# A change to a kernel

A Trainium2 kernel in raw Bass. Each change is traced through the code before it is run; then its result is given, and at the end why.

## The inputs

From the reference program:

~~~python
kernel_name = 'mk_recurrent_d1_jaxref_r4_19575c'
_drawn_inputs = setup_inputs
def setup_inputs(seed: int=0):
    np.random.seed(seed)
    _w = jnp.asarray
    def _L0_attn_setup():
        import jax, jax.numpy as jnp
        import numpy as np
        def soft_clamp(x, lo, hi, sharpness):
            c = (hi + lo) / 2.0
            r = (hi - lo) / 2.0
            xn = (x - c) / (r + 1e-08)
            return jnp.tanh(xn * sharpness) / sharpness * r + c
        key = jax.random.key(seed)
        ks = jax.random.split(key, 7)
        B, L, D, N = (2, 512, 256, 16)
        x = jax.random.normal(ks[0], (B, L, D), dtype=jnp.float32)
        Wdt = jax.random.normal(ks[1], (D, D), dtype=jnp.float32) * 0.02
        bdt = jnp.full((D,), -2.0, dtype=jnp.float32)
        WB = jax.random.normal(ks[2], (N, D), dtype=jnp.float32) * (1.0 / np.sqrt(D))
        WC = jax.random.normal(ks[3], (N, D), dtype=jnp.float32) * (1.0 / np.sqrt(D))
        A_log = jax.random.normal(ks[4], (D, N), dtype=jnp.float32) * 0.1
        Dp = jnp.full((D,), 0.1, dtype=jnp.float32)
        return {'x': x, 'Wdt': Wdt, 'bdt': bdt, 'WB': WB, 'WC': WC, 'A_log': A_log, 'Dp': Dp}
    _L0_attn_in = _L0_attn_setup()
    def _L0_ffn_setup():
        import jax, jax.numpy as jnp
        import numpy as np
        import math
        N_EXP = 8
        TOP_K = 2
        CAPACITY_FACTOR = 1.25
        def _capacity(num_tokens):
            cap = math.floor(TOP_K * CAPACITY_FACTOR * num_tokens / N_EXP)
            cap += cap % 2
            return int(cap)
        key = jax.random.key(seed)
        k1, k2, k3, k4 = jax.random.split(key, 4)
        B, C, d = (4, 256, 256)
        x = jax.random.normal(k1, (B, C, d), dtype=jnp.float32)
        w_g = jax.random.normal(k2, (d, N_EXP), dtype=jnp.float32) * 0.02
        c_fc = jax.random.normal(k3, (N_EXP, d, 4 * d), dtype=jnp.float32) * 0.02
        c_proj = jax.random.normal(k4, (N_EXP, 4 * d, d), dtype=jnp.float32) * 0.02
        return {'x': x, 'w_g': w_g, 'c_fc': c_fc, 'c_proj': c_proj}
    _L0_ffn_in = _L0_ffn_setup()
    _d = {'L0_attn_x': _L0_attn_in['x'], 'L0_attn_Wdt': _L0_attn_in['Wdt'], 'L0_attn_bdt': _L0_attn_in['bdt'], 'L0_attn_WB': _L0_attn_in['WB'], 'L0_attn_WC': _L0_attn_in['WC'], 'L0_attn_A_log': _L0_attn_in['A_log'], 'L0_attn_Dp': _L0_attn_in['Dp'], 'L0_ffn_w_g': _L0_ffn_in['w_g'], 'L0_ffn_c_fc': _L0_ffn_in['c_fc'], 'L0_ffn_c_proj': _L0_ffn_in['c_proj']}
    _x0 = _d['L0_attn_x']
    _d['L0_attn_x'] = jax.random.normal(jax.random.fold_in(jax.random.key(seed), 1), (4, 1024, 256), dtype=_x0.dtype)
    del _x0
    return _d
def setup_inputs(seed=0):
    import zlib
    import numpy as np
    out = dict(_drawn_inputs(seed))
    spreads = {'L0_attn_bdt': (-2.0, 0.6), 'L0_attn_Dp': (0.10000000149011612, 0.6)}
    factors = {'L0_attn_Wdt': 8.0, 'L0_attn_A_log': 8.0}
    for name, (base, spread) in spreads.items():
        noise = np.random.default_rng([zlib.crc32(name.encode()), seed]).standard_normal(out[name].shape)
        drawn = base * np.exp(spread * noise) if base else spread * noise
        out[name] = jnp.asarray(drawn.astype(out[name].dtype))
    for name, factor in factors.items():
        out[name] = (out[name] * factor).astype(out[name].dtype)
    return out
~~~

## The kernel

This version passes the check below. Parts that the changes do not touch are left out, as marked.

~~~python
from contextlib import ExitStack
import concourse.bass as bass
from concourse import mybir
NB, NT, D, NS = 4, 1024, 256, 16
NE, CAP, FF = 8, 1280, 1024
P = 128
DH = D // P
TOK = NB * NT
TILES = TOK // P
CH = NT // P
HALF = 64
NHALF = NT // HALF
BLK = 16
NBLK = NT // BLK
BPB = P // BLK
QUAD = 4
QPB = BLK // QUAD
RING = 2 * BLK
# ... lines 19 to 27 stand in the diff
DT_LO, DT_HI, SHARP = 0.001, 0.1, 0.5
DT_C, DT_R = (DT_HI + DT_LO) / 2, (DT_HI - DT_LO) / 2
# ... lines 30 to 36 stand in the diff
    ctx = ExitStack()
    with ctx:
        def sb(name, shape, dt=f32):
# ... lines 40 to 47 stand in the diff
        ident = sb("ident", [P, P])
        ones = sb("ones", [P, P])
        bsum = sb("bsum", [P, P])
        winmask = sb("winmask", [P, 8])
        zeros = sb("zeros", [P, 2 * D])
# ... lines 53 to 55 left out
        a16 = sb("a16", [P, DH * NS])
        be = sb("be", [P, NT, 2])
        ccol = sb("ccol", [P, BLK + NT])
# ... lines 59 to 66 stand in the diff
        def take(n):
            at[0] += n
            assert at[0] <= ARENA, at[0]
            return arena[:, at[0] - n:at[0]]
        SD = NB * DH * HALF
        tanhb = take(2 * P * HALF).rearrange("p (f s t) -> p f s t", f=2, t=HALF)
        stage = take(2 * 2 * SD).rearrange("p (f w s) -> p f w s", f=2, w=2)
        da = take(RING * P).rearrange("p (t d) -> p t d", d=P)
        ur = take(RING * P).rearrange("p (t d) -> p t d", d=P)
        hr = take(RING * P).rearrange("p (t d) -> p t d", d=P)
        win = take(BLK * NG * WIN).rearrange("p (t c g) -> p t c g", g=NG, c=WIN)
        xt = take(DH * TS).rearrange("p (k s) -> p k s", k=DH)
# ... lines 79 to 86 stand in the diff
        vv = take(P)
        junk = take(2 * P).rearrange("p (f d) -> p f d", f=2)
# ... lines 89 to 96 left out
        at2 = [0]
        def lay(n):
            at2[0] += n
            assert at2[0] <= ARENA, at2[0]
            return arena[:, at2[0] - n:at2[0]]
        xnat = lay(TILES * D).rearrange("p (b i d) -> p b i d", b=NB, i=CH)
        xnT = lay(CH * DH * NB * P).rearrange("p (i k b t) -> p i k b t", i=CH, k=DH, b=NB)
        spl = lay(CH * DH * NB * P).rearrange("p (i k m) -> p i k m", i=CH, k=DH)
# ... lines 105 to 111 stand in the diff
        wdt_sb = lay(DH * D).rearrange("p (k m) -> p k m", k=DH)
        wb_sb = lay(DH * 32).rearrange("p (k m) -> p k m", k=DH)
        wc_sb = lay(DH * 32).rearrange("p (k m) -> p k m", k=DH)
# ... lines 115 to 119 left out
        JT = TILES
# ... lines 121 to 130 left out
        keepm = lay(NE * 2 * JT).rearrange("p (e k j) -> p e k j", e=NE, k=2)
        lows = lay(P)
        top = lay(2 * JT).rearrange("p (k j) -> p k j", k=2)
# ... lines 134 to 145 stand in the diff
            assert at3[0] <= ARENA, at3[0]
            return arena[:, at3[0] - n:at3[0]]
        GR = 4
        xl = end(2 * GR * D).rearrange("p (f g d) -> p f g d", f=2, g=GR)
        yl = end(2 * GR * D).rearrange("p (f g d) -> p f g d", f=2, g=GR)
        g0 = end(2 * GR * D).rearrange("p (f g d) -> p f g d", f=2, g=GR)
        g1 = end(2 * GR * D).rearrange("p (f g d) -> p f g d", f=2, g=GR)
# ... lines 153 to 155 left out
        ps = [ctx.enter_context(nc.psum_tensor(f"ps{i}", [P, 512], f32)) for i in range(8)]
        ld_x = [sem(f"ld_x{k}") for k in range(CH)]
        ld_w = sem("ld_w")
        ld_v = sem("ld_v")
        memz = sem("memz")
        padz = sem("padz")
# ... lines 162 to 165 left out
        xn_ready = sem("xn_ready")
# ... lines 167 to 172 left out
        sp_ready = sem("sp_ready")
# ... lines 174 to 184 left out
        dxn_ready = sem("dxn_ready")
        dx_done = [sem(f"dx_done{k}") for k in range(2)]
        lg_ps = sem("lg_ps")
        rt_in = sem("rt_in")
# ... lines 189 to 191 left out
        gap_exp = sem("gap_exp")
        route_ready = sem("route_ready")
# ... lines 194 to 200 stand in the diff
        h_ready = sem("h_ready")
        q_ready = sem("q_ready")
# ... lines 203 to 206 left out
        ta_ps = sem("ta_ps")
# ... lines 208 to 211 left out
        tanh_done = sem("tanh_done")
        stage_in = sem("stage_in")
# ... lines 214 to 219 left out
        decay_ready = sem("decay_ready")
        y_out = sem("y_out")
        dx_in = sem("dx_in")
        xrow_in = sem("xrow_in")
        xt_tp = sem("xt_tp")
        xt_in = sem("xt_in")
        mm1_ps = sem("mm1_ps")
        gelu_done = sem("gelu_done")
        mm2_ps = sem("mm2_ps")
        ye_sb = sem("ye_sb")
        ye_out = sem("ye_out")
        wf_in = sem("wf_in")
        wp_in = sem("wp_in")
        fin_x = [sem(f"fin_x{k}") for k in range(2)]
        fin_y = [sem(f"fin_y{k}") for k in range(2)]
        fin_g = [sem(f"fin_g{k}") for k in range(2)]
        f_half = sem("f_half")
        f_ready = sem("f_ready")
# ... lines 238 to 246 left out
        for i in range(TPE):
            work += [("up", i, j, 4) for j in range(FC // 2)] + [("turn", i, 0, 1)] + [("down", i, c, 8) for c in range(2)]
        total = sum(w[3] for w in work)
        by_quad, n = [[] for _ in range(P // QUAD)], 0
# ... lines 251 to 256 stand in the diff
            for i in range(CH):
                sp.dma_start(xnat[:, :, i, :], xn_tok[:, :, i, :]).then_inc(ld_x[i], 16)
            sp.dma_start(wdt_sb, wdtT.rearrange("(k p) m -> p k m", p=P)).then_inc(ld_w, 16)
            sp.dma_start(wb_sb, wb.rearrange("(k p) m -> p k m", p=P)).then_inc(ld_w, 16)
            sp.dma_start(wc_sb, wc.rearrange("(k p) m -> p k m", p=P)).then_inc(ld_w, 16)
            sp.dma_start(wg_sb, w_g.rearrange("(k p) m -> p k m", p=P)).then_inc(ld_w, 16)
# ... lines 263 to 274 stand in the diff
                sp.wait_ge(fst_ready, i + 1)
                for h in range(2):
                    sp.dma_start(feed[2 * i + h, :, 0, :].rearrange("p (g t) -> p g t", t=HALF),
                                 dtc[:, i % 2].rearrange("p (g h t) -> p h g t", h=2, t=HALF)[:, h]).then_inc(fst_done[i % 2], 16)
                sp.dma_start(feed[2 * i:2 * i + 2, :, 1, :].rearrange("h p s -> p h s"),
                             dxc[:, i % 2].rearrange("p (h s) -> p h s", h=2)).then_inc(fst_done[i % 2], 16)
            sp.dma_start(feed[NHALF, :, 0, :], dtc[:, 1, 0:SD]).then_inc(fst_done[0], 16)
            sp.dma_start(feed[NHALF, :, 1, :], dxc[:, 1, 0:SD]).then_inc(fst_done[0], 16)
            sp.wait_ge(fst_done[0], 48 * CH // 2 + 32)
            sp.wait_ge(fst_done[1], 48 * CH // 2)
# ... lines 285 to 317 stand in the diff
                        sp.wait_ge(tanh_done, m * 2 + f + 1)
# ... lines 319 to 329 stand in the diff
            sp.wait_ge(decay_ready, NHALF + 1)
            sp.wait_ge(ta_ps, NT // QUAD + 1)
            sp.wait_ge(y_out, 16 * (NBLK + 2) + 1)
            for i in range(CH):
                if i >= 2:
# ... lines 335 to 340 stand in the diff
            sp.wait_ge(o_ready, CH)
# ... lines 342 to 349 stand in the diff
            n = [0]
            def made(ins):
                n[0] += 1
                ins.then_inc(consts, 1)
            g.memset(zeros[:, :], 0.0).then_inc(memz, 1)
# ... lines 355 to 360 left out
            made(g.memset(dtbias[:, :], -DT_C * SHARP / (DT_R + 1e-8)))
            made(g.memset(lows, 1.0))
# ... lines 363 to 369 stand in the diff
            pk = pick[:, :, :].rearrange("p t (g n) -> p t g n", g=NG)
            made(g.affine_select(out=pk, in_=pk, compare_op=ALU.not_equal, fill=1.0, base=0,
                                 pattern=[[-NG, BLK], [-1, NG], [0, NS]], channel_multiplier=1))
            q4 = bsum[:, :].rearrange("p (b c) -> p b c", b=NB)
            made(g.affine_select(out=q4, in_=q4, compare_op=ALU.is_ge, fill=0.0, base=0,
                                 pattern=[[-32, NB], [0, 32]], channel_multiplier=1))
# ... lines 376 to 387 left out
            for i in range(CH + 3):
# ... lines 389 to 391 left out
                if i >= 3:
# ... lines 393 to 414 stand in the diff
                pool.wait_ge(m_ready, count)
                g.tensor_tensor(sv[:, slot, 1:2], mx, neghalf[:, 0:1], ALU.pow).then_inc(s_ready, 1)
            def windows(half, ccols, count, blk):
                pool.wait_ge(s_ready, count)
                g.tensor_tensor(cs, ccols, sv[:, half * BLK:(half + 1) * BLK, 1], ALU.mult).then_inc(cs_ready, 1)
                pool.wait_ge(cs_ready, blk)
# ... lines 421 to 445 stand in the diff
            links = [0]
# ... lines 447 to 488 left out
            v.tensor_scalar(a16[:, :], alog, -1.0 / 16.0, None, ALU.mult).then_inc(a_ready, 1)
            hops = [0]
            def hop(ins):
                hops[0] += 1
                ins.then_inc(rt_chain, 1)
# ... lines 494 to 500 stand in the diff
                hop(v.tensor_reduce(out=top[:, k, :], in_=cur.rearrange("p e j -> p j e"), axis=AX.X, op=ALU.max))
                hop(v.tensor_tensor(tmp, cur, top[:, k, :].unsqueeze(1).broadcast_to([P, NE, JT]), ALU.is_equal))
# ... lines 503 to 517 left out
            hop(v.tensor_tensor(inc, inc, tot, ALU.subtract))
            hop(v.tensor_tensor(inc, inc, ps[7][:, :].rearrange("p (e k j) -> p e k j", e=NE, k=2), ALU.add))
# ... lines 520 to 534 stand in the diff
                v.tensor_copy(dsb, ps[5][:, P:2 * P]).then_inc(e_chain, 1)
                dve.wait_ge(e_chain, i + 1)
                v.scalar_tensor_tensor(be[:, cols, 1], ps[5][:, 0:P], 1.0 / CLAMP ** 2, dsb, ALU.mult, ALU.mult).then_inc(e_used, 1)
            dve.wait_ge(bc_sb, CH)
            for i in range(CH):
# ... lines 540 to 547 left out
                v.tensor_tensor(dxc[:, i % 2].rearrange("p (t b k) -> p k b t", b=NB, k=DH),
                                dtc[:, i % 2].rearrange("p (k b t) -> p k b t", k=DH, b=NB), xnT[:, i], ALU.mult).then_inc(fst_ready, 1)
# ... lines 550 to 556 stand in the diff
            dve.wait_ge(loop_go, 5)
            for s_, c_ in ((T_ready, BLK), (v_ready, BLK), (ac_ready, BLK), (m_ready, BLK), (h_ready, BLK), (q_ready, BLK)):
                dve.sem_inc(s_, c_)
# ... lines 560 to 595 left out
            def last_product(i):
# ... lines 597 to 600 left out
                v.tensor_tensor(sl[:, f], sl[:, f], yl[:, f], ALU.mult).then_inc(f_mul, 1)
                dve.wait_ge(f_mul, i + 1)
                if i >= 2:
                    dve.wait_ge(o_out[f], 16 * (i // 2))
# ... lines 605 to 611 stand in the diff
                    v.tensor_scalar(fm[:, f, b, :], g0[:, f, b, :], wsel[:, 0, b * CH + i:b * CH + i + 1], None,
                                    ALU.mult).then_inc(f_half, 1)
                for b in range(NB):
                    dve.wait_ge(f_half, NB * i + b + 1)
                    v.scalar_tensor_tensor(fm[:, f, b, :], g1[:, f, b, :], wsel[:, 1, b * CH + i:b * CH + i + 1],
                                           fm[:, f, b, :], ALU.mult, ALU.add).then_inc(f_ready, 1)
# ... lines 618 to 621 left out
        def _(act):
# ... lines 623 to 629 left out
            act.wait_ge(consts, CONSTS)
            a.activation(alog, alog, ACT.Tanh, scale=0.1).then_inc(a_tanh, 1)
# ... lines 632 to 637 stand in the diff
                    last = a.activation(xnT[:, i, k].rearrange("p b t -> p (b t)"), ps[TURN_BANKS[i % 2][k]][:, :], ACT.Copy)
                last.then_inc(xt_sb, 1)
            turned(0)
            for i in range(CH):
# ... lines 642 to 646 left out
                for k in range(DH):
                    a.activation(rel[:, i % 2, k, :], ps[2 + k][:, :], ACT.Relu, bias=bdt_sb[:, k:k + 1])
                    last = a.activation(spl[:, i, k, :], ps[2 + k][:, :], ACT.Abs, bias=bdt_sb[:, k:k + 1])
                last.then_inc(z_used, 1)
                act.wait_ge(z_used, i + 1)
                link(a.activation(spl[:, i], spl[:, i], ACT.Exp, scale=-1.0))
                a.activation(spl[:, i], spl[:, i], ACT.Ln, bias=1.0).then_inc(sp_half, 1)
# ... lines 654 to 659 stand in the diff
                if i + 2 < CH:
                    soft_clamp(i + 2)
                if i == 0:
# ... lines 663 to 672 stand in the diff
            act.sem_inc(da_done, 2)
# ... lines 674 to 702 stand in the diff
                a.activation(ysb, ps[3][:, 0:P], ACT.Copy).then_inc(y_sb, 1)
            with act.Fori(0, CH) as m:
                for g in range(BPB):
# ... lines 706 to 709 left out
                    for q in range(QPB):
# ... lines 711 to 724 left out
                        for kind, i, j, _ in by_quad[g * QPB + q]:
                            if kind == "up":
                                if j == 0:
                                    act.wait_ge(mm2_ps, m * (TPE * 2) + (i * 2 + 1))
                                act.wait_ge(mm1_ps, m * (TPE * FC // 2) + (i * FC // 2 + j + 2))
                                a.activation(hid[:, 2 * j:2 * j + 2, :].rearrange("p c s -> p (c s)"), ps[4 + j % 2][:, :],
                                             ACT.Gelu).then_inc(gelu_done, 1)
                            elif kind == "turn":
                                act.wait_ge(xt_tp, m * TPE + (i + 2))
# ... lines 734 to 740 stand in the diff
                        if g % 4 == 0 and q == 0:
                            act.wait_ge(stage_in, m * 32 + (16 * (f + 2)))
                            act.wait_ge(ta_ps, m * (P // QUAD) + (f * (HALF // QUAD) + 1))
                        last = tanh_ops(1 - f, 2 * (QPB * (g % 4) + q), 2)
# ... lines 745 to 757 left out
        def _(pe):
# ... lines 759 to 770 left out
            for i in range(CH):
# ... lines 772 to 789 left out
                for b in range(NB):
                    j = b * CH + i
                    for k in range(DH):
                        last = t.matmul(ps[6][:, j * NE:(j + 1) * NE], xnT[:, i, k, b, :], wg_sb[:, k, :],
                                        start=k == 0, stop=k == DH - 1)
                if i == CH - 1:
                    last.then_inc(lg_ps, 1)
            pe.wait_ge(rt_in, 1)
# ... lines 798 to 803 stand in the diff
                    pe.wait_ge(e_used, i)
                for b in range(NB):
                    for k in range(DH):
                        t.matmul(ps[5][32 * b:32 * b + 32, 0:P], ones[:, 0:32], sq[:, k, b * P:(b + 1) * P],
# ... lines 808 to 813 stand in the diff
            pe.sem_inc(mm1_ps, 1)
            pe.sem_inc(mm2_ps, 1)
            pe.sem_inc(y_done, 1)
            pe.sem_inc(ta_ps, 1)
            def turn_rows(n):
                for k in range(DH):
# ... lines 820 to 832 stand in the diff
                pe.wait_ge(dx_in, (n + 1) * 16)
                t.matmul(ps[3][:, 0:P], ident[:, :], dxt, start=True, stop=False)
                for j in range(BLK):
                    last = t.matmul(ps[3][:, 0:P], win[:, j, BLK - 1 - j:2 * BLK - 1 - j, :].rearrange("p c g -> p (c g)"), hr[:, half * BLK + j, :],
# ... lines 837 to 839 left out
            with pe.Fori(0, CH) as m:
                for g in range(BPB):
# ... lines 842 to 845 left out
                    for q in range(QPB):
# ... lines 847 to 858 left out
                        for kind, i, j, _ in by_quad[g * QPB + q]:
                            if kind == "up":
# ... lines 861 to 864 left out
                                pe.wait_ge(gelu_done, m * (TPE * FC // 2) + (i * FC // 2 + j + 1))
                                for c in range(2):
                                    for k in range(DH):
                                        last = t.matmul(ps[4 + j % 2][:, c * TS:(c + 1) * TS],
                                                        wf[:, k, (2 * j + c) * P:(2 * j + c + 1) * P], xt[:, k, :],
# ... lines 870 to 876 stand in the diff
                                    if i == 0:
                                        pe.wait_ge(wp_in, m * 16 + 16)
                                    pe.wait_ge(gelu_done, m * (TPE * FC // 2) + ((i + 1) * FC // 2 + 2))
                                    pe.wait_ge(ye_sb, m * TPE + (i + 1))
                                for k in range(FC):
                                    last = t.matmul(ps[7][:, j * D:(j + 1) * D], hid[:, k, j * P:(j + 1) * P], wp[:, k, :],
# ... lines 883 to 923 left out
~~~

## The check

Each version is built for the chip and then run in the instruction-level simulator with its race detector on. The run must end, and the outputs must be finite and agree with the reference within bounds. A version can fail by a data race, a semaphore race, a deadlock, NaN or inf, wrong values, a read of memory that it has not written, or a refusal by the build. The simulator fills memory that was never written with NaN and refuses most reads of bytes that still belong to an earlier tile.

## Change 1, to the kernel above

~~~diff
--- before.py
+++ after.py
@@ -19,9 +19,8 @@
 SLOTS = NE * CAP
 TS = 256
 TPE = CAP // TS
-PADROWS = 2 * TS
-TRASH = SLOTS + PADROWS
-XE_ROWS = TRASH + 2 * TOK
+SC = SLOTS // P
+EC = CAP // P
 YPAD = 2 * BLK
 FC = FF // P
 CLAMP = 20.0
@@ -30,7 +29,7 @@
 WIN = 2 * BLK - 1
 NG = NB * DH
 TURN_BANKS = ((0, 1), (5, 7))
-CONSTS = 20
+CONSTS = 22
 def build(nc, x, wdtT, bdt, wb, wc, a_log, dpar, w_g, c_fc, c_proj, out):
     f32, bf16, i32 = mybir.dt.float32, mybir.dt.bfloat16, mybir.dt.int32
     ALU, ACT, AX = mybir.AluOpType, mybir.ActivationFunctionType, mybir.AxisListType
@@ -40,8 +39,8 @@
             return ctx.enter_context(nc.sbuf_tensor(name, shape, dt))
         def sem(name):
             return ctx.enter_context(nc.semaphore(name))
-        xe = nc.dram_tensor("xe", (XE_ROWS, D), f32, kind="Internal").ap()
-        ye = nc.dram_tensor("ye", (SLOTS, D), f32, kind="Internal").ap()
+        xnd = nc.dram_tensor("xnd", (TOK + P, D), f32, kind="Internal").ap()
+        moe = nc.dram_tensor("moe", (2 * TOK + P, D), f32, kind="Internal").ap()
         feed = nc.dram_tensor("feed", (NHALF + 1, P, 2, NB * DH * HALF), f32, kind="Internal").ap()
         dx = nc.dram_tensor("dx", (NT + YPAD, NB, D), f32, kind="Internal").ap()
         ys = nc.dram_tensor("ys", (NT + YPAD, NB, D), f32, kind="Internal").ap()
@@ -59,8 +58,10 @@
         mv = sb("mv", [P, TILES, 2])
         rstd = sb("rstd", [P, TILES])
         wsel = sb("wsel", [P, 2, TILES])
-        src_i = sb("src_i", [P, 2, TILES], i32)
-        dst_i = sb("dst_i", [P, 2, TILES], i32)
+        slot_src = sb("slot_src", [P, SC + EC], i32)
+        slot_dst = sb("slot_dst", [P, SC], i32)
+        src_now = sb("src_now", [P, EC], i32)
+        dst_now = sb("dst_now", [P, EC], i32)
         ARENA = 40704
         arena = sb("arena", [P, ARENA])
         at = [0]
@@ -79,8 +80,8 @@
         hid = take(FC * TS).rearrange("p (k s) -> p k s", k=FC)
         xrow = take(2 * D).rearrange("p (c d) -> p c d", c=2)
         yrow = take(2 * D).rearrange("p (c d) -> p c d", c=2)
-        wf = sb("wf", [P, DH, FF])
-        wp = sb("wp", [P, FC, D])
+        wf = sb("wf", [P, DH, FF])[:, :, :]
+        wp = sb("wp", [P, FC, D])[:, :, :]
         ysb = take(P)
         xin = take(P)
         dxt = take(P)
@@ -105,7 +106,7 @@
         rel = lay(2 * DH * NB * P).rearrange("p (f k m) -> p f k m", f=2, k=DH)
         dtc = lay(2 * 2 * SD).rearrange("p (f s) -> p f s", f=2)
         dxc = lay(2 * 2 * SD).rearrange("p (f s) -> p f s", f=2)
-        sq = lay(DH * NB * P).rearrange("p (k m) -> p k m", k=DH)
+        sq = rel[:, 0]
         sqb = lay(P)
         dsb = lay(P)
         dxn = lay(2 * NB * D).rearrange("p (f b d) -> p f b d", f=2, b=NB)
@@ -134,12 +135,25 @@
         eix = lay(2 * JT).rearrange("p (k j) -> p k j", k=2)
         rank = lay(2 * JT).rearrange("p (k j) -> p k j", k=2)
         keep = lay(2 * JT).rearrange("p (k j) -> p k j", k=2)
-        row = lay(2 * JT).rearrange("p (k j) -> p k j", k=2)
-        trash = lay(2 * JT).rearrange("p (k j) -> p k j", k=2)
-        trash_i = lay(2 * JT).bitcast(i32).rearrange("p (k j) -> p k j", k=2)
+        lo = lay(2 * JT).rearrange("p (k j) -> p k j", k=2)
+        hi = lay(2 * JT).rearrange("p (k j) -> p k j", k=2)
+        rank_i = lay(2 * JT).bitcast(i32).rearrange("p (k j) -> p k j", k=2)
+        lo_i = lay(2 * JT).bitcast(i32).rearrange("p (k j) -> p k j", k=2)
+        hi_i = lay(2 * JT).bitcast(i32).rearrange("p (k j) -> p k j", k=2)
+        rowid = lay(2 * JT).rearrange("p (k j) -> p k j", k=2)
+        rowid_i = lay(2 * JT).bitcast(i32).rearrange("p (k j) -> p k j", k=2)
+        cols_i = lay(P).bitcast(i32)
+        cols = lay(P)
+        pcol = lay(1)
+        acc = lay(SC)
+        free = lay(SC)
+        dt0 = lay(SD)
+        lohot = wp.rearrange("p k d -> p (k d)").rearrange("p (f n c) -> p f n c", f=2, n=8)
+        wflat = wf.rearrange("p k d -> p (k d)")
+        hihot = wflat[:, 0:8 * SC].rearrange("p (n c) -> p n c", n=8)
+        hirow = wflat[:, 8 * SC:24 * SC].rearrange("p (f n c) -> p f n c", f=2, n=8)
         pw = lay(4 * JT).rearrange("p (k j) -> p k j", k=4)
         alog = lay(DH * NS)
-        prologue_words = at2[0]
         at3 = [0]
         def end(n):
             at3[0] += n
@@ -194,7 +208,14 @@
         a_tanh = sem("a_tanh")
         a_exp = sem("a_exp")
         a_ready = sem("a_ready")
-        scat_done = sem("scat_done")
+        xn_out = sem("xn_out")
+        lo_ready = sem("lo_ready")
+        hi_half = sem("hi_half")
+        hi_ready = sem("hi_ready")
+        hot_used = sem("hot_used")
+        slots_ready = sem("slots_ready")
+        dt0_ready = sem("dt0_ready")
+        rows_staged = sem("rows_staged")
         loop_go = sem("loop_go")
         init_win = sem("init_win")
         T_ready = sem("T_ready")
@@ -251,6 +272,16 @@
         for w in work:
             by_quad[min(P // QUAD - 1, (n + w[3] // 2) * (P // QUAD) // total)].append(w)
             n += w[3]
+        at_step = {}
+        for qd, items in enumerate(by_quad):
+            for kind, i, j, _ in items:
+                if kind == "turn" or (kind == "down" and j == 1):
+                    for c in range(2):
+                        k = qd * QUAD - BLK + 2 * QUAD
+                        while k in at_step:
+                            k += 1
+                        at_step[k] = (kind, i, c)
+        assert min(at_step) >= 0 and max(at_step) < P, at_step
         block = ctx.enter_context(nc.Block())
         @block.sync
         def _(sp):
@@ -263,12 +294,9 @@
             sp.dma_start(bdt_sb, bdt.rearrange("(k p) -> p k", p=P), allow_slow_non_contiguous=True).then_inc(ld_v, 16)
             sp.dma_start(alog.rearrange("p (k n) -> p k n", k=DH), a_log.rearrange("(k p) n -> p k n", p=P)).then_inc(ld_v, 16)
             sp.dma_start(dpb, dpar.rearrange("(a d) -> a d", a=1).broadcast_to([P, D])).then_inc(ld_v, 16)
-            sp.wait_ge(memz, 1)
-            sp.dma_start(xe[0:TRASH, :].rearrange("(r p) d -> p r d", p=P),
-                         zeros[:, 0:D].unsqueeze(1).broadcast_to([P, TRASH // P, D])).then_inc(padz, 16)
-            for b in range(NB):
-                sp.dma_start(dx[0:YPAD, b, :], zeros[0:YPAD, 0:D]).then_inc(padz, 16)
-            for i in range(CH):
+            for i in range(CH):
+                sp.wait_ge(xn_ready, i + 1)
+                sp.dma_start(xnd[0:TOK, :].rearrange("(b i p) d -> p b i d", p=P, i=CH)[:, :, i, :], xnat[:, :, i, :]).then_inc(xn_out, 16)
                 sp.wait_ge(dxn_ready, i + 1)
                 sp.dma_start(dx_tok[:, i], dxn[:, i % 2]).then_inc(dx_done[i % 2], 16)
             for i in range(CH):
@@ -285,33 +313,21 @@
             for k in range(2):
                 sp.wait_ge(dx_done[k], 16 * CH // 2)
             sp.sem_inc(loop_go, 1)
+            sp.wait_ge(padz, 16 * (NB + 3))
             sp.wait_ge(loop_go, 5)
             sp.sem_inc(y_out, 1)
-            sp.sem_inc(ye_out, 1)
             sp.dma_start(stage[:, 0, :, :], feed[0]).then_inc(stage_in, 16)
-            sp.dma_start(xrow, xe[0:TS, :].rearrange("(c p) d -> p c d", p=P)).then_inc(xrow_in, 16)
-            sp.wait_ge(xt_tp, 1)
-            sp.dma_start(xrow, xe[TS:2 * TS, :].rearrange("(c p) d -> p c d", p=P)).then_inc(xrow_in, 16)
             def load_dx(n, at):
                 sp.wait_ge(y_done, n + 1)
                 sp.dma_start(dxt, dx[at, :, :].rearrange("t b (k d) -> (t b k) d", k=DH)).then_inc(dx_in, 16)
             def store_y(n, at):
                 sp.wait_ge(y_sb, n + 1)
                 sp.dma_start(ys[at, :, :].rearrange("t b (k d) -> (t b k) d", k=DH), ysb).then_inc(y_out, 16)
-            def experts_rows(m, kind, i, j):
-                if kind == "turn":
-                    sp.wait_ge(xt_tp, m * TPE + i + 2)
-                    sp.dma_start(xrow, xe[bass.ds(m * CAP + (i + 2) * TS, TS), :]
-                                 .rearrange("(c p) d -> p c d", p=P)).then_inc(xrow_in, 16)
-                if kind == "down" and j == 1:
-                    sp.wait_ge(ye_sb, m * TPE + i + 2)
-                    sp.dma_start(ye[bass.ds(m * CAP + i * TS, TS), :]
-                                 .rearrange("(c p) d -> p c d", p=P), yrow).then_inc(ye_out, 16)
             with sp.Fori(0, CH) as m:
                 sp.wait_ge(mm1_ps, m * (TPE * FC // 2) + 1)
-                sp.dma_start(wf[:, :, :], c_fc[bass.ds(m, 1), :, :].rearrange("e (k p) f -> p (e k) f", p=P)).then_inc(wf_in, 16)
+                sp.dma_start(wf, c_fc[bass.ds(m, 1), :, :].rearrange("e (k p) f -> p (e k) f", p=P)).then_inc(wf_in, 16)
                 sp.wait_ge(mm2_ps, m * (TPE * 2) + 1)
-                sp.dma_start(wp[:, :, :], c_proj[bass.ds(m, 1), :, :].rearrange("e (k p) d -> p (e k) d", p=P)).then_inc(wp_in, 16)
+                sp.dma_start(wp, c_proj[bass.ds(m, 1), :, :].rearrange("e (k p) d -> p (e k) d", p=P)).then_inc(wp_in, 16)
                 for g in range(BPB):
                     if g % 4 == 0:
                         f = g // 4
@@ -319,11 +335,7 @@
                         sp.dma_start(stage[:, 1 - f, :, :].rearrange("p w s -> p (w s)"),
                                      feed[bass.ds(m * 2 + f + 1, 1), :, :, :].rearrange("h p w s -> p (h w s)")).then_inc(stage_in, 16)
                     load_dx(m * BPB + g, bass.ds(m * P + g * BLK, BLK))
-                    for kind, i, j, _ in sum(by_quad[g * QPB:g * QPB + 2], []):
-                        experts_rows(m, kind, i, j)
                     store_y(m * BPB + g, bass.ds(m * P + g * BLK, BLK))
-                    for kind, i, j, _ in sum(by_quad[g * QPB + 2:(g + 1) * QPB], []):
-                        experts_rows(m, kind, i, j)
             for n in range(NBLK, NBLK + 2):
                 load_dx(n, slice(n * BLK, (n + 1) * BLK))
                 store_y(n, slice(n * BLK, (n + 1) * BLK))
@@ -335,6 +347,11 @@
                     sp.wait_ge(o_ready, i - 1)
                 sp.dma_start(xl[:, i % 2], xn_tok[:, :, i, :]).then_inc(fin_x[i % 2], 16)
                 sp.dma_start(yl[:, i % 2], ys_tok[:, i]).then_inc(fin_y[i % 2], 16)
+                if i == 0:
+                    sp.wait_ge(ye_out, 32 * NE * TPE + 1)
+                for k, to in enumerate((g0, g1)):
+                    sp.dma_start(to[:, i % 2], moe[k * TOK:(k + 1) * TOK, :].rearrange("(b i p) d -> p b i d", p=P, i=CH)[:, :, i, :])\
+                        .then_inc(fin_g[i % 2], 16)
                 if i >= 1:
                     sp.wait_ge(o_ready, i)
                     sp.dma_start(out_tok[:, :, i - 1, :], ol[:, (i - 1) % 2]).then_inc(o_out[(i - 1) % 2], 16)
@@ -342,8 +359,7 @@
             sp.dma_start(out_tok[:, :, CH - 1, :], ol[:, (CH - 1) % 2]).then_inc(o_out[(CH - 1) % 2], 16)
             for k in range(2):
                 sp.wait_ge(o_out[k], 16 * CH // 2)
-            sp.wait_ge(padz, 16 * (NB + 1))
-            sp.wait_ge(ye_out, 16 * NE * TPE + 1)
+            sp.wait_ge(xn_out, 16 * CH)
         @block.gpsimd
         def _(pool):
             g = nc.gpsimd
@@ -363,7 +379,9 @@
             made(g.memset(keepm, 1.0))
             made(g.memset(ccol[:, 0:BLK], 0.0))
             made(g.iota(iom_i, pattern=[[1, NE], [0, JT]], base=-NE, channel_multiplier=0))
-            made(g.iota(trash_i, pattern=[[TOK, 2], [P, JT]], base=TRASH, channel_multiplier=1))
+            made(g.iota(rowid_i, pattern=[[TOK, 2], [P, JT]], base=-2 * TOK, channel_multiplier=1))
+            made(g.iota(cols_i, pattern=[[1, P]], base=0, channel_multiplier=0))
+            made(g.memset(slot_src[:, SC:], 0))
             pool.wait_ge(consts, n[0])
             made(g.affine_select(out=ident[:, :], in_=ident[:, :], compare_op=ALU.not_equal, fill=1.0, base=0,
                                  pattern=[[-1, P]], channel_multiplier=1))
@@ -393,22 +411,35 @@
                     c = i - 3
                     pool.wait_ge(sp_half, c + 1)
                     g.tensor_tensor(spl[:, c], spl[:, c], rel[:, c % 2], ALU.add).then_inc(sp_ready, 1)
-            pool.wait_ge(padz, 16 * (NB + 1))
-            pool.wait_ge(route_ready, 1)
-            pool.wait_ge(xn_ready, CH)
-            for b in range(NB):
-                for i in range(CH):
-                    for k in range(2):
-                        g.indirect_dma_start(
-                            out=xe, out_offset=bass.IndirectOffsetOnAxis(ap=dst_i[:, k, b * CH + i:b * CH + i + 1], axis=0),
-                            in_=xnat[:, b, i, :], in_offset=None,
-                            bounds_check=XE_ROWS - 1, oob_is_err=True).then_inc(scat_done, 16)
-            pool.wait_ge(scat_done, 16 * 2 * TILES)
+            for n in range(CH):
+                pool.wait_ge(hi_half, n + 1)
+                if n >= 2:
+                    pool.wait_ge(hot_used, n - 1)
+                g.tensor_tensor(hirow[:, n % 2], hihot,
+                                rowid.rearrange("p k j -> p (k j)")[:, 8 * n:8 * (n + 1)].unsqueeze(2).broadcast_to([P, 8, SC]),
+                                ALU.mult).then_inc(hi_ready, 1)
             pool.sem_inc(loop_go, 1)
             pool.wait_ge(loop_go, 5)
             g.memset(win, 0.0).then_inc(init_win, 1)
             g.memset(sv, 1.0).then_inc(init_win, 1)
             pool.wait_ge(init_win, 2)
+            pool.sem_inc(ye_out, 1)
+            def gather(c, rows):
+                g.indirect_dma_start(out=xrow[:, c, :], out_offset=None, in_=xnd,
+                                     in_offset=bass.IndirectOffsetOnAxis(ap=rows, axis=0),
+                                     bounds_check=TOK + P - 1, oob_is_err=True).then_inc(xrow_in, 16)
+            def scatter(c, rows):
+                g.indirect_dma_start(out=moe, out_offset=bass.IndirectOffsetOnAxis(ap=rows, axis=0),
+                                     in_=yrow[:, c, :], in_offset=None,
+                                     bounds_check=2 * TOK + P - 1, oob_is_err=True).then_inc(ye_out, 16)
+            pool.wait_ge(slots_ready, 1)
+            pool.wait_ge(xn_out, 16 * CH)
+            pool.wait_ge(padz, 16 * (NB + 3))
+            gather(0, slot_src[:, 0:1])
+            gather(1, slot_src[:, 1:2])
+            pool.wait_ge(xt_tp, 1)
+            gather(0, slot_src[:, 2:3])
+            gather(1, slot_src[:, 3:4])
             pool.sem_inc(win_ready, 1)
             pool.sem_inc(s_ready, BLK)
             def scale_of(slot, count):
@@ -421,25 +452,29 @@
                 pool.wait_ge(y_done, blk + 1)
                 g.tensor_tensor(win[:, :, BLK - 1, :], cs.unsqueeze(2).broadcast_to([P, BLK, NG]),
                                 winmask[:, :].unsqueeze(1).broadcast_to([P, BLK, NG]), ALU.mult).then_inc(win_ready, 1)
-            with pool.Fori(0, NT // RING) as r:
-                for k in range(RING):
-                    scale_of((k - 1) % RING, r * RING + (k + 1 + BLK))
+            with pool.Fori(0, CH) as m:
+                for k in range(P):
+                    scale_of((k - 1) % RING, m * P + (k + 1 + BLK))
                     if k % BLK == 0:
-                        windows(1 - k // BLK, ccol[:, bass.ds(r * RING + k, BLK)], r * RING + (k + 1 + BLK), r * 2 + (k // BLK + 1))
+                        windows(1 - k // BLK % 2, ccol[:, bass.ds(m * P + k, BLK)], m * P + (k + 1 + BLK), m * BPB + (k // BLK + 1))
+                    if k == 1:
+                        pool.wait_ge(xrow_in, m * (32 * TPE) + 64)
+                        pool.wait_ge(ye_out, m * (32 * TPE) + 1)
+                        g.tensor_copy(src_now[:, :], slot_src[:, bass.ds(m * EC + 4, EC)]).then_inc(rows_staged, 1)
+                        g.tensor_copy(dst_now[:, :], slot_dst[:, bass.ds(m * EC, EC)]).then_inc(rows_staged, 1)
+                        pool.wait_ge(rows_staged, m * 2 + 2)
+                    if k in at_step:
+                        kind, i, c = at_step[k]
+                        if kind == "turn":
+                            if c == 0:
+                                pool.wait_ge(xt_tp, m * TPE + (i + 2))
+                            gather(c, src_now[:, 2 * i + c:2 * i + c + 1])
+                        else:
+                            if c == 0:
+                                pool.wait_ge(ye_sb, m * TPE + (i + 2))
+                            scatter(c, dst_now[:, 2 * i + c:2 * i + c + 1])
             scale_of(RING - 1, NT + 1 + BLK)
             windows(1, ccol[:, NT:NT + BLK], NT + 1 + BLK, NBLK + 1)
-            pool.wait_ge(ye_out, 16 * NE * TPE + 1)
-            pool.wait_ge(decay_ready, NHALF + 1)
-            pool.wait_ge(ta_ps, NT // QUAD + 1)
-            for i in range(CH):
-                if i >= 2:
-                    pool.wait_ge(f_ready, NB * (i - 1))
-                for b in range(NB):
-                    for k, to in enumerate((g0, g1)):
-                        g.indirect_dma_start(
-                            out=to[:, i % 2, b, :], out_offset=None, in_=ye,
-                            in_offset=bass.IndirectOffsetOnAxis(ap=src_i[:, k, b * CH + i:b * CH + i + 1], axis=0),
-                            bounds_check=SLOTS - 1, oob_is_err=True).then_inc(fin_g[i % 2], 16)
         @block.vector
         def _(dve):
             v = nc.vector
@@ -494,7 +529,9 @@
                 dve.wait_ge(rt_chain, hops[0])
             dve.wait_ge(lg_ps, 1)
             hop(v.tensor_copy(iom, iom_i))
-            hop(v.tensor_copy(trash, trash_i))
+            hop(v.tensor_copy(rowid, rowid_i))
+            hop(v.tensor_copy(cols, cols_i))
+            hop(v.tensor_scalar(pcol, rowid[:, 0, 0:1], float(2 * TOK), None, ALU.add))
             hop(v.tensor_copy(lg, ps[6][:, 0:NE * JT].rearrange("p (j e) -> p e j", e=NE)))
             for k in range(2):
                 cur = lg if k == 0 else lgw
@@ -520,15 +557,29 @@
             hop(v.tensor_tensor(inc, inc, ohf, ALU.mult))
             hop(v.tensor_reduce(out=rank, in_=inc.rearrange("p e k j -> p k j e"), axis=AX.X, op=ALU.add))
             hop(v.tensor_scalar(keep, rank, float(CAP), None, ALU.is_lt))
-            hop(v.tensor_scalar(row, eix, float(NE), float(CAP), ALU.add, ALU.mult))
-            hop(v.tensor_tensor(row, row, rank, ALU.add))
-            hop(v.tensor_tensor(rank, row, keep, ALU.mult))
-            hop(v.tensor_copy(src_i[:, :, :], rank))
-            hop(v.tensor_tensor(row, row, trash, ALU.subtract))
-            hop(v.tensor_tensor(row, row, keep, ALU.mult))
-            hop(v.tensor_tensor(row, row, trash, ALU.add))
-            v.tensor_copy(dst_i[:, :, :], row)
+            hop(v.tensor_copy(rank_i, rank))
+            v.tensor_scalar(lo_i, rank_i, P - 1, None, ALU.bitwise_and)
+            hop(v.tensor_scalar(hi_i, rank_i, P.bit_length() - 1, None, ALU.logical_shift_right))
+            v.tensor_copy(lo, lo_i)
+            v.tensor_copy(hi, hi_i)
+            hop(v.tensor_scalar(eix, eix, float(NE), float(EC), ALU.add, ALU.mult))
+            hop(v.scalar_tensor_tensor(hi, hi, 1.0, eix, ALU.add, ALU.add))
+            hop(v.tensor_tensor(hi, hi, keep, ALU.mult))
+            v.tensor_scalar(hi, hi, -1.0, None, ALU.add).then_inc(rt_in, 1)
             v.tensor_tensor(wsel[:, :, :], pw[:, 2:4, :], keep, ALU.mult).then_inc(route_ready, 1)
+            def one_hot(n):
+                def each(a, c):
+                    return a.rearrange("p k j -> p (k j)")[:, 8 * n:8 * (n + 1)].unsqueeze(2).broadcast_to([P, 8, c])
+                if n >= 2:
+                    dve.wait_ge(hot_used, n - 1)
+                v.tensor_tensor(lohot[:, n % 2], cols.unsqueeze(1).broadcast_to([P, 8, P]), each(lo, P), ALU.is_equal)\
+                    .then_inc(lo_ready, 1)
+                if n >= 1:
+                    dve.wait_ge(hi_ready, n)
+                else:
+                    dve.wait_ge(rt_in, 2)
+                v.tensor_tensor(hihot, cols[:, 0:SC].unsqueeze(1).broadcast_to([P, 8, SC]), each(hi, SC), ALU.is_equal)\
+                    .then_inc(hi_half, 1)
             def norm_of_input(i):
                 cols = slice(i * P, (i + 1) * P)
                 dve.wait_ge(e_ps, i + 1)
@@ -550,7 +601,20 @@
                 if i >= 1:
                     norm_of_input(i - 1)
                 v.tensor_tensor(sqb, be[:, i * P:(i + 1) * P, 0], be[:, i * P:(i + 1) * P, 0], ALU.mult).then_inc(sqb_ready, 1)
+                one_hot(i)
+                if i == 0:
+                    v.tensor_scalar(dt0.rearrange("p (g t) -> p g t", t=HALF),
+                                    spl[:, 0].rearrange("p k (b h t) -> p h (k b) t", b=NB, h=2)[:, 0],
+                                    DT_R / SHARP, DT_C, ALU.mult, ALU.add).then_inc(dt0_ready, 1)
             norm_of_input(CH - 1)
+            dve.wait_ge(hot_used, CH)
+            hop(v.tensor_scalar(acc, ps[7][:, 0:SC], float(2 * TOK), None, ALU.add))
+            hop(v.tensor_scalar(free, acc, float(2 * TOK), pcol, ALU.is_equal, ALU.mult))
+            hop(v.tensor_tensor(acc, acc, free, ALU.add))
+            v.tensor_copy(slot_dst[:, :], acc)
+            hop(v.tensor_scalar(free, acc, float(TOK), -float(TOK), ALU.is_ge, ALU.mult))
+            hop(v.tensor_tensor(free, free, acc, ALU.add))
+            v.tensor_copy(slot_src[:, 0:SC], free).then_inc(slots_ready, 1)
             dve.wait_ge(e_used, CH)
             dve.wait_ge(route_ready, 1)
             dve.sem_inc(loop_go, 1)
@@ -605,7 +669,7 @@
                 v.tensor_tensor(ol[:, f], sl[:, f], xl[:, f], ALU.add).then_inc(o_ready, 1)
             for i in range(CH):
                 f = i % 2
-                dve.wait_ge(fin_g[f], 16 * 2 * NB * (i // 2 + 1))
+                dve.wait_ge(fin_g[f], 32 * (i // 2 + 1))
                 if i >= 2:
                     dve.wait_ge(silu_done, i - 1)
                 for b in range(NB):
@@ -632,6 +696,14 @@
             act.wait_ge(a_tanh, 1)
             a.activation(alog, alog, ACT.Exp, scale=10.0).then_inc(a_exp, 1)
             a.preload_act_table_set("natural_log_exp_and_others")
+            act.wait_ge(memz, 1)
+            act.wait_ge(ld_x[CH - 1], 16)
+            for k in range(2):
+                act.dma_start(moe[k * TOK:(k + 1) * TOK, :].rearrange("(r p) d -> p r d", p=P),
+                              zeros[:, 0:D].unsqueeze(1).broadcast_to([P, TILES, D])).then_inc(padz, 16)
+            act.dma_start(xnd[TOK:TOK + P, :], zeros[:, 0:D]).then_inc(padz, 16)
+            for b in range(NB):
+                act.dma_start(dx[0:YPAD, b, :], zeros[0:YPAD, 0:D]).then_inc(padz, 16)
             def turned(i):
                 act.wait_ge(xt_ps, i + 1)
                 for k in range(DH):
@@ -654,6 +726,13 @@
             def soft_clamp(i):
                 act.wait_ge(sp_ready, i + 1)
                 a.activation(spl[:, i], spl[:, i], ACT.Tanh, bias=dtbias[:, :], scale=SHARP / (DT_R + 1e-8)).then_inc(th_ready, 1)
+            def tanh_ops(f, first, count, dt_=None):
+                src = (stage[:, f, 0, :] if dt_ is None else dt_).rearrange("p (k b t) -> p b k t", b=NB, k=DH)
+                dst = tanhb[:, f, :, :].rearrange("p (b k n) t -> p b k n t", b=NB, k=DH)
+                for c in range(first, first + count):
+                    k, n_ = divmod(c, NS)
+                    last = a.activation(dst[:, :, k, n_, :], src[:, :, k, :], ACT.Tanh, scale=a16[:, c:c + 1])
+                return last
             soft_clamp(0)
             soft_clamp(1)
             for i in range(CH):
@@ -663,10 +742,19 @@
                     act.wait_ge(gap_ready, 1)
                     a.activation(pw[:, 3, :], pw[:, 0, :], ACT.Exp).then_inc(gap_exp, 1)
                 act.wait_ge(fst_ready, i + 1)
+                if i == 0:
+                    act.wait_ge(sp_ready, CH)
                 if i >= 1:
                     act.wait_ge(e_ps, i)
                 a.activation(sq.rearrange("p k (b t) -> p k b t", b=NB), dxc[:, i % 2].rearrange("p (t b k) -> p k b t", b=NB, k=DH),
                              ACT.Square).then_inc(sq_ready, 1)
+                if i == 0:
+                    act.wait_ge(xn_out, 16 * CH)
+                    act.wait_ge(dxn_ready, CH)
+                    act.wait_ge(a_ready, 1)
+                    act.wait_ge(dt0_ready, 1)
+                last = tanh_ops(0, 4 * i, 4, dt0)
+            last.then_inc(tanh_done, 1)
             act.wait_ge(sq_ready, CH)
             act.sem_inc(loop_go, 1)
             act.wait_ge(loop_go, 5)
@@ -674,29 +762,19 @@
             act.sem_inc(u_done, 1)
             act.sem_inc(gelu_done, 2)
             act.sem_inc(ye_sb, 1)
-            def tanh_ops(f, first, count):
-                src = stage[:, f, 0, :].rearrange("p (k b t) -> p b k t", b=NB, k=DH)
-                dst = tanhb[:, f, :, :].rearrange("p (b k n) t -> p b k n t", b=NB, k=DH)
-                for c in range(first, first + count):
-                    k, n_ = divmod(c, NS)
-                    last = a.activation(dst[:, :, k, n_, :], src[:, :, k, :], ACT.Tanh, scale=a16[:, c:c + 1])
-                return last
             def decay_ops(f):
                 for c in range(4):
                     flat = tanhb[:, f, c * 32:(c + 1) * 32, :].rearrange("p s t -> p (s t)")
                     last = a.activation(flat, flat, ACT.Exp, scale=16.0)
                 return last
-            act.wait_ge(a_ready, 1)
-            act.wait_ge(stage_in, 16)
-            tanh_ops(0, 0, DH * NS).then_inc(tanh_done, 1)
             act.wait_ge(tanh_done, 1)
             decay_ops(0).then_inc(decay_ready, 1)
-            act.wait_ge(xt_tp, 1)
-            a.activation(xt.rearrange("p k s -> p (k s)"), ps[6][:, :], ACT.Copy).then_inc(xt_in, 1)
             def inputs_out_of_psum(n):
                 act.wait_ge(x_ps, n + 1)
                 a.activation(xin, ps[3][:, P:2 * P], ACT.Copy).then_inc(x_sb, 1)
             inputs_out_of_psum(0)
+            act.wait_ge(xt_tp, 1)
+            a.activation(xt.rearrange("p k s -> p (k s)"), ps[6][:, :], ACT.Copy).then_inc(xt_in, 1)
             def y_out_of_psum(n):
                 act.wait_ge(y_done, n + 2)
                 act.wait_ge(y_out, n * 16 + 1)
@@ -734,7 +812,7 @@
                                 a.activation(xt.rearrange("p k s -> p (k s)"), ps[6][:, :], ACT.Copy).then_inc(xt_in, 1)
                             elif j == 1:
                                 act.wait_ge(mm2_ps, m * (TPE * 2) + (i * 2 + 3))
-                                act.wait_ge(ye_out, m * (16 * TPE) + (i * 16 + 1))
+                                act.wait_ge(ye_out, m * (32 * TPE) + (i * 32 + 1))
                                 a.activation(yrow.rearrange("p c d -> p (c d)"), ps[7][:, :], ACT.Copy).then_inc(ye_sb, 1)
                         if q == QPB - 1:
                             inputs_out_of_psum(m * BPB + (g + 1))
@@ -798,6 +876,13 @@
             flat = ohb.rearrange("p e k j -> p (e k j)")
             t.matmul(ps[7][:, :], lows, flat, start=True, stop=True)
             t.matmul(ps[6][:, :], ones[:, :], flat, start=True, stop=True).then_inc(rank_ps, 1)
+            def slots(n):
+                pe.wait_ge(lo_ready, n + 1)
+                pe.wait_ge(hi_ready, n + 1)
+                for c in range(8):
+                    last = t.matmul(ps[7][:, 0:SC], lohot[:, n % 2, c, :], hirow[:, n % 2, c, :],
+                                    start=n == 0 and c == 0, stop=n == CH - 1 and c == 7)
+                last.then_inc(hot_used, 1)
             for i in range(CH):
                 pe.wait_ge(sq_ready, i + 1)
                 if i >= 1:
@@ -808,6 +893,7 @@
                                  start=k == 0, stop=k == DH - 1)
                 pe.wait_ge(sqb_ready, i + 1)
                 t.matmul(ps[5][:, P:2 * P], bsum[:, :], sqb, start=True, stop=True).then_inc(e_ps, 1)
+                slots(i)
             pe.wait_ge(e_ps, CH)
             pe.sem_inc(loop_go, 1)
             pe.wait_ge(loop_go, 5)
@@ -820,13 +906,13 @@
                     for c in range(2):
                         last = t.transpose(ps[6][:, k * TS + c * P:k * TS + (c + 1) * P], xrow[:, c, k * P:(k + 1) * P], ident[:, :])
                 return last
-            pe.wait_ge(xrow_in, 16)
-            turn_rows(0).then_inc(xt_tp, 1)
             def turn_inputs(f, block_):
                 c = block_ * P
                 return t.transpose(ps[3][:, P:2 * P], stage[:, f, 1, c:c + P], ident[:, :])
             pe.wait_ge(stage_in, 16)
             turn_inputs(0, 0).then_inc(x_ps, 1)
+            pe.wait_ge(xrow_in, 32)
+            turn_rows(0).then_inc(xt_tp, 1)
             def output(n, count, half):
                 pe.wait_ge(win_ready, n + 1)
                 pe.wait_ge(h_ready, count)
@@ -870,7 +956,7 @@
                                                         start=k == 0, stop=k == DH - 1)
                                 last.then_inc(mm1_ps, 1)
                             elif kind == "turn":
-                                pe.wait_ge(xrow_in, m * (16 * TPE) + 16 * (i + 2))
+                                pe.wait_ge(xrow_in, m * (32 * TPE) + 32 * (i + 2))
                                 turn_rows(i + 1).then_inc(xt_tp, 1)
                             else:
                                 if j == 0:
~~~

### Trace

1. The hunks, in order.
   - Constants: `SC`=80, `EC`=10; `CONSTS` 22.
   - DRAM: `xe`/`ye` become `xnd` (4224 rows) and `moe` (8320 rows).
   - SBUF: `slot_src` [P,90], `slot_dst` [P,80], `src_now`, `dst_now`; `wf`/`wp` become APs.
   - Prologue layout: `sq` aliases `rel[:,0]`; new `lo`..`dt0`; one-hots alias `wp`/`wf`.
   - Semaphores; `at_step`.
   - SP: stores to `xnd`, expert row DMAs dropped, `moe` loads at the end.
   - Pool: constants, `hirow`, gathers and scatters in the loop.
   - DVE: slot table, `one_hot`, `dt0`, `slot_src`/`slot_dst`, `fin_g` 32.
   - ACT: zero-fill DMAs, early `tanh_ops`, `ye_out` counts.
   - PE: `slots` into `ps[7]`, `xrow_in` counts.

2. Constants and space. `made` gains the `cols_i` iota and the `slot_src` memset, and `trash_i` becomes `rowid_i`: 20+2=22, agreed. Arena prologue: removed 1024+192, added 448+256+1+80+80+512=1377, net +161 words. The total includes left-out lines, so it cannot be formed. Separate tensors grow by 760-512=248 bytes. `lohot` needs 2*8*128=2048 words, equal to `wp`; `hihot`+`hirow` need 24*80=1920 of the 2048 in `wf`. The loop DMAs into both wait on `mm1_ps`/`mm2_ps`, incremented by PE after `loop_go` 5. Closed.

3. Slot arithmetic. `rowid` = -8192 + 4096k + 128j + p, never zero. `hi` = keep*(hi+1+10e)-1, so a dropped pair is -1 and matches no column. `slots(n)` covers pairs 8n..8n+7; eight trips cover all 64. `acc` = sum+8192: a filled slot gives 0..8191, an empty one 8192+p after `free` is added. The source subtracts 4096 when `acc` >= 4096: 0..4095 for tokens, 4096+p for empties, which are the zero rows `xnd[TOK:TOK+P]`. Indices stay below the bounds. Values are right.

4. One-hot buffering. `lohot` is doubled; trip n waits `hot_used` n-1. `hihot` is single; trip n waits `hi_ready` n. `hirow` is doubled with the same `hot_used` wait. Trip 0 waits `rt_in` 2, which DVE's own `hi` write gives. In bank 7 the DVE read of the rank matmul (`inc + ps[7]`) precedes `lo_ready` on DVE; the final read waits `hot_used` 8. No collision.

5. Does the early tanh overwrite live data? `tanhb[:,0]` is arena words 0..8191, exactly `xnat`. `act.wait_ge(xn_out, 16 * CH)` and `dxn_ready` CH cover the store and the D product; the transposes were consumed by ACT itself through `xt_ps`. `sq` on `rel[:,0]` waits `sp_ready` 8, after Pool's last read of `rel`. Square 0 is issued before these waits, so `e_ps` 1 is not blocked. Closed.

6. Gather counts. Prologue gathers give 64. PE's turn i waits 160m+32(i+2): m=0,i=0 needs 64, present; m=7,i=4 needs 1312 of 1344. `slot_src` at m=7 reads columns 74..83, inside 90. The tail columns are zero, so the surplus gathers read row 0. `src_now` is rewritten at k=1 after `xrow_in` 160m+64, meaning every issued gather. Closed.

7. Can Pool block the scan? Turn 0 has n=16, quad 16*32/165=3, step 4; down 0 has quad 5, step 12; the last down has quad 31, step 116. All lie between 0 and 127 and after k=1. Step 4 waits for PE's quad 3. The PE waits of that quad are left out. From `output`'s `win_ready` n+1 and `windows` blk, PE group g would need Pool step 16(g-1) if it emits output g, which is earlier than 4*quad-8. No cycle is visible.

8. Scatter order. `scatter(0,..)` and `scatter(1,..)` sit at successive steps, and only c=0 waits (`ye_sb`). Nothing waits on `ye_out` between them. Tile i against tile i-1 is ordered by ACT's `ye_out` 160m+32i+1. Do c=0 and c=1 share destination rows? Every empty slot at partition p goes to row 8192+p. Experts average 8192/8=1024 pairs against 1280 slots, so tile 4 (ranks 1024..1279) has both columns mostly empty: both DMAs write the same rows of `moe`. The Trainium skill (DMA page) says two DMAs on one engine or queue are not ordered; only the completion semaphore orders them. The replaced design gave each dropped pair a row of its own. The bytes are never read and both writes are zeros, so the values do not suffer, but two DRAM writes to the same rows are unordered.

9. The hand-over at `loop_go`. ACT's loop now ends with `tanh_ops(0, 28, 4, dt0)`, which reads `dt0`, incrementing `tanh_done`; then come `act.wait_ge(sq_ready, CH)` and `act.sem_inc(loop_go, 1)`. The eighth Square precedes those tanhs, so the wait does not cover them. The Trainium skill (PSUM page) warns that a sequencer-only increment can fire while earlier engine work is in flight. `act.wait_ge(tanh_done, 1)` comes only after the increment.
   Likewise DVE increments `loop_go` without waiting `slots_ready`, though `slot_src`'s copy reads `free`.

10. Who may write those words? Visible loop buffers reach word 39040 at `junk`, followed by left-out takes; `sv`, memset by Pool straight after `loop_go` 5, is not printed and may lie there. `dt0` starts at 35425 plus the left-out prologue buffers; the named ones (`lg`, `lgw`, `tmp`, `iom`, `iom_i`, `inc`, `ohf`, `tot`, `ohb`, `dpb`, `wg_sb`, `bdt_sb`) come to about 3600, so near 39030 to 39540 if no others exist. An overlap with small loop buffers is possible but not proved. In time DVE's hop chain would hide it; as ordering it is open.

11. Remaining places. `padz`: 2+1+4=7 DMAs, and 16*(NB+3)=112 agrees. `fin_g` gets two DMAs, 32 per trip. SP waits `ye_out` 1281 before reading `moe`, and `moe` was zero-filled behind `padz`, so dropped pairs read zeros. `dt0` matches the (k b) t order of `stage`. `slot_dst` is copied before `slot_src` on the same FIFO engine, and Pool waits `slots_ready`. The `loop_go` counts still come to five.

12. Weighing. Values, counts and bounds close, and no deadlock shows. Two orderings stay open: the paired scatters into shared spare rows of `moe`, met on any balanced routing, and the `dt0`/`free` reads not covered before `loop_go`. The first is firm from printed lines, though its bytes are harmless and the detector may not follow indirect rows; the second depends on addresses left out. If the version fails, a data race is the expected form, and it is the forecast by a small margin.

Verdict before the run: it fails with a data race (chance of passing: 46 in 100).

### Result

The version failed with a semaphore race.

~~~text
SemaphoreRace: PE (I-3833) waits for semaphore $172 stage_in >= 16, which can be met by SP (I-141) (incremented it to 16) and also by SP (I-172) (incremented it to 32): on hardware the wait may pass after either.
~~~

## Trying a fix

PE's prologue wait for `stage_in` at 16 should be met by SP's load of `feed[0]`, I-141. I-172, which raises the count to 32, is the loop's first load: it waits for `tanh_done` at 1. Before the change, ACT raised that only after `act.wait_ge(stage_in, 16)`. Now the tanhs read `dt0`, the wait is gone, and `tanh_done` reaches 1 without the load, so both loads' increments can mix. SP must see 16 before issuing I-172; a wait on SP restores this and keeps the early tanhs. Later loads still follow ACT's loop waits. Two more hand-overs have no wait: ACT and DVE raise `loop_go` without waiting for the last tanh or `slot_src` copy; whether the arena words these read are reused depends on lines left out. Each gets a wait as a precaution.

~~~diff
--- before.py
+++ after.py
@@ -318,4 +318,5 @@
             sp.sem_inc(y_out, 1)
             sp.dma_start(stage[:, 0, :, :], feed[0]).then_inc(stage_in, 16)
+            sp.wait_ge(stage_in, 16)
             def load_dx(n, at):
                 sp.wait_ge(y_done, n + 1)
@@ -618,4 +619,5 @@
             dve.wait_ge(e_used, CH)
             dve.wait_ge(route_ready, 1)
+            dve.wait_ge(slots_ready, 1)
             dve.sem_inc(loop_go, 1)
             dve.wait_ge(loop_go, 5)
@@ -757,4 +759,5 @@
             last.then_inc(tanh_done, 1)
             act.wait_ge(sq_ready, CH)
+            act.wait_ge(tanh_done, 1)
             act.sem_inc(loop_go, 1)
             act.wait_ge(loop_go, 5)
~~~

The loop's first stage load now follows all sixteen increments that PE counts, so its own increments cannot stand in for them. The added waits change no count or space; each is met by an instruction issued earlier on the same engine, so none can deadlock. The remaining risk is a fault hidden behind this one, chiefly the paired scatters of empty slots into the same spare rows of `moe`, which no wait separates. A pass is somewhat likelier than not. Chance of passing: 66 in 100.

The patched version stopped with an error in the simulator.

~~~text
RuntimeError: Attempt to update semaphore #189 ye_out in software dma but it must start at 0 and instead its value is 1
~~~

### A second try, on top of the first

The first fault is gone; another that it hid now shows. The simulator stops at the first software DMA on `ye_out`, whose value is already 1. The Trainium skill's DMA page asks for a dedicated DMA semaphore that is 0 at its first DMA use. `pool.sem_inc(ye_out, 1)` supplies the 1, which the `+ 1` waits need. The old stores came from SP; the change moved them to Pool's `scatter` and kept the seed. The scatters need a semaphore of their own: Pool waits on it and adds 32 per tile to `ye_out`, so no printed `ye_out` count changes. `xrow_in` has no seed. Step 8's open scatters are mended by the same semaphore: the second waits for the first, since both may write row 8192 + p.

~~~diff
--- before.py
+++ after.py
@@ -217,4 +217,5 @@
         dt0_ready = sem("dt0_ready")
         rows_staged = sem("rows_staged")
+        scat_done = sem("scat_done")
         loop_go = sem("loop_go")
         init_win = sem("init_win")
@@ -433,5 +434,5 @@
                 g.indirect_dma_start(out=moe, out_offset=bass.IndirectOffsetOnAxis(ap=rows, axis=0),
                                      in_=yrow[:, c, :], in_offset=None,
-                                     bounds_check=2 * TOK + P - 1, oob_is_err=True).then_inc(ye_out, 16)
+                                     bounds_check=2 * TOK + P - 1, oob_is_err=True).then_inc(scat_done, 16)
             pool.wait_ge(slots_ready, 1)
             pool.wait_ge(xn_out, 16 * CH)
@@ -474,5 +475,10 @@
                             if c == 0:
                                 pool.wait_ge(ye_sb, m * TPE + (i + 2))
+                            else:
+                                pool.wait_ge(scat_done, m * (32 * TPE) + (32 * i + 16))
                             scatter(c, dst_now[:, 2 * i + c:2 * i + c + 1])
+                    if at_step.get(k - 2, ("", 0, 0))[::2] == ("down", 1):
+                        pool.wait_ge(scat_done, m * (32 * TPE) + (32 * at_step[k - 2][1] + 32))
+                        pool.sem_inc(ye_out, 32)
             scale_of(RING - 1, NT + 1 + BLK)
             windows(1, ccol[:, NT:NT + BLK], NT + 1 + BLK, NBLK + 1)
~~~

`scat_done` starts at 0 and only the scatters raise it. Each tile's 32 reaches `ye_out` two steps after its second scatter; by step 7 the last starts near step 116, so the relay falls inside the 128 steps. After eight experts `ye_out` holds 1281, as SP expects. Pool waits only for its own DMAs there, so no cycle arises. One more semaphore is needed, and faults in the parts left out may still show; a pass is likelier than not. Chance of passing: 70 in 100.

The patched version passed the check.

The runs confirm two cures: SP's `stage_in` wait removed the first message, and unseeded `scat_done` the second; the patched version was not run on a chip. The wait between paired scatters was not tested alone; the waits on `tanh_done` and `slots_ready` before `loop_go` rest on a suspected overlap that depends on left-out lines. Given up is the pair's overlap, and Pool now waits on scatters at more steps inside the scan.

## Why change 1 failed

For DMAs on one semaphore, as with `stage_in` here, an increment that a wait does not count is safe only when ordered after the wait, or after the increments it counts. Before the change, ACT's wait on the first load, ahead of the tanhs, gave that order. By the DMA page that step 8 cites, DMAs in flight on one semaphore can fill each other's count, seen as stale reads on trn2; a chip could therefore transpose stale `stage` words (not run on a chip).

The second fault has its own rule, on the same page: a DMA's semaphore is dedicated and starts at 0. In the simulator the seeded stores from SP had passed; the refusal came for software DMA.

The trace in hindsight. No step visited `stage_in`. Step 5 tested the early tanh for overwritten data alone, and step 9 followed the moved `tanh_done` only towards `loop_go`. What SP's kept wait on it had implied was not checked; the removed `act.wait_ge(stage_in, 16)` shows the loss. Step 12's "Two orderings stay open" was therefore false: a third was open as well.

Its "counts and bounds close" missed the seed. Step 11 relied on the 1 in 1281 without asking whether Pool's DMAs may start from it.

The data race that step 12 forecast was not the form of the failure. Step 8's pair of scatters is a real ordering gap, but no message names it; the patched version closes it with a wait between the scatters. It also adds the waits that steps 9 and 10 found missing, so its pass does not show whether either doubt would have failed the check.

To carry over. When a change moves the producer of a semaphore to an earlier source, list what each kept wait on it used to imply, above all that an earlier DMA had landed before the next DMA on the same semaphore is issued. When it moves a DMA to another engine, check that its semaphore may still be seeded.
